# A change to a kernel

A Trainium2 kernel in raw Bass. Each change is traced through the code before it is run; then its result is given, and at the end why.

## The inputs

From the reference program:

~~~python
kernel_name = 'mk_sandwich_d1_jaxref_r4_2e9ffb'
_drawn_inputs = setup_inputs
def setup_inputs(seed: int=0):
    np.random.seed(seed)
    _w = jnp.asarray
    def _L0_attn_setup():
        import math
        import jax, jax.numpy as jnp
        import numpy as np
        N_HEADS = 16
        D_EMBED = 256
        key = jax.random.key(seed)
        ks = jax.random.split(key, 5)
        b, l, d = (2, 512, D_EMBED)
        return {'x': jax.random.normal(ks[0], (b, l, d), dtype=jnp.float32), 'w_in': jax.random.normal(ks[1], (3 * d, d), dtype=jnp.float32) * 0.02, 'b_in': jax.random.normal(ks[2], (3 * d,), dtype=jnp.float32) * 0.02, 'w_out': jax.random.normal(ks[3], (d, d), dtype=jnp.float32) * 0.02, 'b_out': jax.random.normal(ks[4], (d,), dtype=jnp.float32) * 0.02}
    _L0_attn_in = _L0_attn_setup()
    def _L0_ffn_setup():
        import jax, jax.numpy as jnp
        import numpy as np
        B, S, D, F, E, R = (4, 512, 256, 1024, 8, 4)
        key = jax.random.key(seed)
        ks = jax.random.split(key, 8)
        s_in = 1.0 / np.sqrt(D)
        s_ff = 1.0 / np.sqrt(F)
        return {'hidden_states': jax.random.normal(ks[0], (B, S, D), jnp.float32), 'gate_W': jax.random.normal(ks[1], (E, D), jnp.float32) * s_in, 'gate_b': jnp.zeros((E,), jnp.float32), 'wi_W': jax.random.normal(ks[2], (F, D), jnp.float32) * s_in, 'wi_b': jnp.zeros((F,), jnp.float32), 'wo_W': jax.random.normal(ks[3], (D, F), jnp.float32) * s_ff, 'wo_b': jnp.zeros((D,), jnp.float32), 'lora_A': jax.random.normal(ks[4], (E, R, D), jnp.float32) * s_in, 'lora_B': jax.random.normal(ks[5], (E, F, R), jnp.float32) * 0.02}
    _L0_ffn_in = _L0_ffn_setup()
    _d = {'L0_attn_x': _L0_attn_in['x'], 'L0_attn_w_in': _L0_attn_in['w_in'], 'L0_attn_b_in': _L0_attn_in['b_in'], 'L0_attn_w_out': _L0_attn_in['w_out'], 'L0_attn_b_out': _L0_attn_in['b_out'], 'L0_ffn_gate_W': _L0_ffn_in['gate_W'], 'L0_ffn_gate_b': _L0_ffn_in['gate_b'], 'L0_ffn_wi_W': _L0_ffn_in['wi_W'], 'L0_ffn_wi_b': _L0_ffn_in['wi_b'], 'L0_ffn_wo_W': _L0_ffn_in['wo_W'], 'L0_ffn_wo_b': _L0_ffn_in['wo_b'], 'L0_ffn_lora_A': _L0_ffn_in['lora_A'], 'L0_ffn_lora_B': _L0_ffn_in['lora_B']}
    _x0 = _d['L0_attn_x']
    _d['L0_attn_x'] = jax.random.normal(jax.random.fold_in(jax.random.key(seed), 1), (8, 512, 256), dtype=_x0.dtype)
    del _x0
    return _d
def setup_inputs(seed=0):
    import zlib
    import numpy as np
    out = dict(_drawn_inputs(seed))
    spreads = {'L0_ffn_gate_b': (0.0, 0.1), 'L0_ffn_wi_b': (0.0, 0.1), 'L0_ffn_wo_b': (0.0, 0.1)}
    factors = {}
    for name, (base, spread) in spreads.items():
        noise = np.random.default_rng([zlib.crc32(name.encode()), seed]).standard_normal(out[name].shape)
        drawn = base * np.exp(spread * noise) if base else spread * noise
        out[name] = jnp.asarray(drawn.astype(out[name].dtype))
    for name, factor in factors.items():
        out[name] = (out[name] * factor).astype(out[name].dtype)
    return out
~~~

## The kernel

This version passes the check below. Parts that the changes do not touch are left out, as marked.

~~~python
from contextlib import ExitStack
import numpy as np
import concourse.bass as bass
from concourse import mybir
F32 = mybir.dt.float32
F32R = mybir.dt.float32r
BF16 = mybir.dt.bfloat16
ALU = mybir.AluOpType
ACT = mybir.ActivationFunctionType
AX_X = mybir.AxisListType.X
B, L, D, H, F, E, R = 8, 512, 256, 16, 1024, 8, 4
NT = L // 128
EPS = 1e-5
PIECES = 5
XB = 4
PAIRS = 32
NS = 6
GATE_STEPS = 16
BV, BO, BW = slice(0, 256), slice(256, 512), slice(512, 768)
ALL, HALVES = (0, 1, 2, 3), ((0, 1), (2, 3))
def flat(ap):
    return ap.rearrange("p a b -> p (a b)")
def sandwich(nc, x, wqk, wv, bqk, wout, wgate, wi, lora, wib, wo, brows, bg, ident, out):
    with ExitStack() as ctx:
        def sb(name, shape, dt=F32):
            return ctx.enter_context(nc.sbuf_tensor(name, shape, dt))
        def sem(name):
            return ctx.enter_context(nc.semaphore(name))
        ps = [ctx.enter_context(nc.psum_tensor(f"ps{i}", [128, 512], F32)) for i in range(NS)]
        pu = [ctx.enter_context(nc.psum_tensor(f"pu{i}", [128, 512], F32)) for i in range(8 - NS)]
        xb = sb("xb", [128, XB, NT, D])
        xn = sb("xn", [128, NT, D])
        xnT = sb("xnT", [128, 2, 2, L], F32R)
        qk = sb("qk", [128, 4, 2, L], F32R)
        stack = sb("stack", [128, PIECES, 2, 2, L], F32R)
        vo = sb("vo", [128, 2, NT, D])
        oT = sb("oT", [128, 2, L])
        y = sb("y", [128, NT, D])
        y2 = sb("y2", [128, NT, D])
# ... lines 40 to 44 left out
        wi_r = sb("wi_r", [128, 2, 2, F], F32R)
        wo_r = sb("wo_r", [128, 2, 8, D], F32R)
        lb_r = sb("lb_r", [98, F], F32R)
        br_r = sb("br_r", [3, 768], BF16)
        wout_s = sb("wout_s", [128, 2, D])
        bqk_s = sb("bqk_s", [128, 4])
        wg_s = sb("wg_s", [128, 2, 40])
        bg_s = sb("bg_s", [40, 1])
        id_s = sb("id_s", [128, 128])
        ones_r = sb("ones_r", [3, 128], BF16)
        halves = sb("halves", [128, NT])
        w8 = sb("w8", [128, NT, E])
        nmax = sb("nmax", [128, 8])
# ... lines 58 to 70 left out
        wqk_st = flat(oT[:]).rearrange("p (c m) -> p c m", c=2)
        wv_st = y[:, 0:2, :]
        rows_st = flat(y2[0:1, 0:3, :])
        rest = y2[0:1, 3, :]
        rows23 = flat(vo[0:1, 0]).bitcast(BF16).rearrange("p (a b) -> p a b", a=2)
        wi_st = flat(vo[:, 1, :, :])
        wo_st = xb[:, 2:4].rearrange("p x t d -> p (x t d)").rearrange("p (f d) -> p f d", f=8)
        lst = flat(y2[0:98])
# ... lines 79 to 83 left out
        bg_loaded, wout_loaded, lora_loaded, rows_moved = sem("bg_l"), sem("wout_l"), sem("lora_l"), sem("rows_m")
        lora_moved = sem("lora_m")
        stacked = [sem(f"stacked{i}") for i in range(PIECES)]
        stored = [sem(f"stored{i}") for i in range(XB + 1)]
        const_set, rows_split = sem("const_set"), sem("rows_split")
        qk_split, v_split = sem("qk_split"), sem("v_split")
        late_high, late_low = sem("late_high"), sem("late_low")
        scored, maxed, exped = sem("scored"), sem("maxed"), sem("exped")
# ... lines 92 to 105 left out
        def tensor(e):
            turn = [0]
            def take(unit, signal, value):
                while turn[0] % len(banks) in filling:
                    turn[0] += 1
# ... lines 111 to 123 left out
            def pair(g):
                if g >= B * PAIRS:
                    return
                piece, t, c = g // 8, g % 8 // 2, g % 2
                if g % 8 == 0:
                    e.wait_ge(stacked[piece % PIECES], 128 * (piece // PIECES + 1))
                for p in range(2):
                    i = 2 * g + p
                    st = stack[64 * p:64 * p + 64, piece % PIECES]
                    if i >= NS:
                        e.wait_ge(exped, i - NS + 1)
                    e.matmul(ps[i % NS][:], st[:, 0, c, t * 128:(t + 1) * 128], st[:, 1, c, :], start=True,
                             stop=True).then_inc(scored, 1)
            def transposes(bank, src, c):
                for t in range(NT):
                    p = e.transpose(bank[:, t * 128:(t + 1) * 128], src[:, t, c * 128:(c + 1) * 128], id_s[:])
                return p
            def x_t(b, c):
                if here(b):
                    bank = banks[take(("xnT", b, c), xnT_low, 2 * b + c + 1)]
                    e.wait_ge(normed[0], 4 * b + 4)
                    transposes(bank, xn, c).then_inc(xnT_ps, 1)
            def q_k(b, m):
                if here(b):
                    bank = banks[take(("qk", b, m), qk_low, 4 * b + m + 1)]
                    if m == 0:
                        e.wait_ge(xnT_low, 2 * b + 2)
                    three(bank[:], lambda a, k: wqk_r[:, a, k, m * 128:(m + 1) * 128], lambda a, k: xnT[:, a, k, :],
                          (0, 1), True, True).then_inc(qk_ps, 1)
            def value(b, u):
                if here(b):
                    bank = banks[take(("v", b, u), v_here, 2 * b + u + 1)]
                    for k in range(2):
                        t = 2 * u + k
                        o = bank[:, k * 256:(k + 1) * 256]
                        three(o, lambda a, c: xnT[:, a, c, t * 128:(t + 1) * 128], lambda a, c: wv_r[:, a, c, :],
                              (0, 1), True, False)
                        p = e.matmul(o, ones_r[:], br_r[:, BV], start=False, stop=True)
                    p.then_inc(v_ps, 1)
            def o_t(b, c):
                if here(b):
                    bank = banks[take(("oT", b, c), oT_here, 2 * b + c + 1)]
                    e.wait_ge(scaled, 4 * b + 4)
                    transposes(bank, vo[:, b % 2], c).then_inc(oT_ps, 1)
            def project(b, u):
                if here(b):
                    bank = banks[take(("y", b, u), y_here, 2 * b + u + 1)]
                    e.wait_ge(oT_here, 2 * b + 2)
                    for k in range(2):
                        t = 2 * u + k
                        o = bank[:, k * 256:(k + 1) * 256]
                        for c in range(2):
                            e.matmul(o, oT[:, c, t * 128:(t + 1) * 128], wout_s[:, c, :], start=c == 0, stop=False)
                        p = e.matmul(o, ones_r[:], br_r[:, BO], start=False, stop=True)
                    p.then_inc(y_ps, 1)
            def y_t(b, c):
                if here(b):
                    bank = banks[take(("yT", b, c), yT_low, 2 * b + c + 1)]
                    e.wait_ge(normed[2], 4 * b + 4)
                    transposes(bank, y, c).then_inc(yT_ps, 1)
            def gate(b):
                if here(b):
                    bank = banks[take(("gate", b), gT_here, b + 1)]
                    e.wait_ge(yT_low, 2 * b + 2)
                    three(bank[0:40, :], lambda a, c: wg_r[:, a, c, :], lambda a, c: yT[:, a, c, :], (0, 1), True,
                          True).then_inc(gate_ps, 1)
            def gate_t(b):
                if here(b):
                    bank = banks[take(("gs", b), gated, GATE_STEPS * b + 1)]
                    e.wait_ge(gT_here, b + 1)
                    for t in range(NT):
                        p = e.transpose(bank[:, t * 40:(t + 1) * 40], gT[:, t * 128:(t + 1) * 128], id_s[0:40, 0:40])
                    p.then_inc(gs_ps, 1)
            def masked_t(b):
                if here(b):
                    bank = banks[take(("lt", b), lt_here, b + 1)]
                    e.wait_ge(gated, GATE_STEPS * b + GATE_STEPS)
                    for t in range(NT):
                        p = e.transpose(bank[0:98, t * 128:(t + 1) * 128], ms[:, t, :], id_s[:])
                    p.then_inc(lt_ps, 1)
            def f1(b, f):
                if here(b):
                    bank = banks[take(("f1", b, f), f1_low, 8 * b + f + 1)]
                    three(bank[:], lambda a, c: wi_r[:, a, c, f * 128:(f + 1) * 128], lambda a, c: yT[:, a, c, :],
                          (0, 1), True, False)
                    if f == 0:
                        e.wait_ge(lt_here, b + 1)
                    e.matmul(bank[:], lb_r[:, f * 128:(f + 1) * 128], lt_r[:], start=False, stop=True).then_inc(f1_ps, 1)
            def f2(b, t, part):
                if here(b):
                    u, k = divmod(t, 2)
# ... lines 215 to 228 left out
            e.wait_ge(qk_split, 5)
            q_k(0, 0), q_k(0, 1), q_k(0, 2), q_k(0, 3)
            e.wait_ge(v_split, 2)
            e.wait_ge(rows_moved, 32)
            e.wait_ge(const_set, 11)
            value(0, 0), value(0, 1)
            pair(0), pair(1)
            for b in range(B):
                def slot(s):
                    pair(PAIRS * b + s + 2)
                if b == 1:
                    e.wait_ge(wout_loaded, 16)
                    e.wait_ge(late_low, 11)
                    e.wait_ge(lora_moved, 16)
                slot(0), f1(b - 2, 5)
                slot(1), f1(b - 2, 6)
                slot(2), f1(b - 2, 7)
                slot(3), o_t(b - 1, 0)
                slot(4), o_t(b - 1, 1)
                slot(5), x_t(b + 1, 0)
                slot(6), project(b - 1, 0)
                slot(7), project(b - 1, 1)
                slot(8), x_t(b + 1, 1)
                slot(9), q_k(b + 1, 0)
                slot(10), q_k(b + 1, 1)
                slot(11), q_k(b + 1, 2)
                slot(12), q_k(b + 1, 3)
                slot(13), f2(b - 2, 0, 0)
                slot(14), f2(b - 2, 0, 1)
                slot(15), f2(b - 2, 1, 0)
                slot(16), f2(b - 2, 1, 1), y_t(b - 1, 0)
                slot(17)
                slot(18), y_t(b - 1, 1)
                slot(19), f2(b - 2, 2, 0)
                slot(20), gate(b - 1)
                slot(21), f2(b - 2, 2, 1)
                slot(22), gate_t(b - 1), f2(b - 2, 3, 0)
                slot(23), f2(b - 2, 3, 1)
                slot(24), value(b + 1, 0)
                slot(25), value(b + 1, 1)
                slot(26), masked_t(b - 1)
                slot(27), f1(b - 1, 0)
                slot(28), f1(b - 1, 1)
                slot(29), f1(b - 1, 2)
                slot(30), f1(b - 1, 3)
                slot(31), f1(b - 1, 4)
            b = B - 1
            f1(b - 1, 5), f1(b - 1, 6), f1(b - 1, 7)
            for bank in ps:
                held[len(banks)] = (exped, 2 * PAIRS * B)
                banks.append(bank)
# ... lines 280 to 289 left out
        def scalar(e):
            def pair(g):
                b, k = divmod(g, PAIRS)
                j, t, c = k // 8, k % 8 // 2, k % 2
                for p in range(2):
                    i = 2 * g + p
                    h = 8 * c + 2 * j + p
                    if b >= 2 and k == 0 and p == 0:
                        e.wait_ge(ratioed, 2 * (b - 2) + 2)
                    e.wait_ge(maxed, i + 1)
                    e.activation(ps[i % NS][:], ps[i % NS][:], ACT.Exp, bias=nmax[:, i % 8:i % 8 + 1],
                                 accum_out=ssum[:, b % 2, t, h:h + 1]).then_inc(exped, 1)
            def x_t(b, c):
                if here(b):
                    e.wait_ge(xnT_ps, 2 * b + c + 1)
                    e.activation(xnT[:, 0, c], bank_of["xnT", b, c][:], ACT.Copy).then_inc(xnT_high, 1)
            def q_k(b, m):
                if here(b):
                    if m == 0 and b:
                        for piece in range(4 * b - 4, 4 * b):
                            e.wait_ge(stacked[piece % PIECES], 128 * (piece // PIECES + 1))
                    e.wait_ge(qk_ps, 4 * b + m + 1)
                    e.activation(qk[:, m // 2 * 2, m % 2], bank_of["qk", b, m][:], ACT.Identity,
                                 bias=bqk_s[:, m:m + 1]).then_inc(qk_high, 1)
            def value(b, u):
                if here(b):
                    e.wait_ge(v_ps, 2 * b + u + 1)
                    e.activation(flat(vo[:, b % 2, 2 * u:2 * u + 2, :]), bank_of["v", b, u][:],
                                 ACT.Copy).then_inc(v_here, 1)
            def o_t(b, c):
                if here(b):
                    e.wait_ge(oT_ps, 2 * b + c + 1)
                    e.activation(oT[:, c, :], bank_of["oT", b, c][:], ACT.Copy).then_inc(oT_here, 1)
            def project(b, u):
                if here(b):
                    e.wait_ge(y_ps, 2 * b + u + 1)
                    e.activation(flat(y[:, 2 * u:2 * u + 2, :]), bank_of["y", b, u][:], ACT.Copy).then_inc(y_here, 1)
            def y_t(b, c):
                if here(b):
                    e.wait_ge(yT_ps, 2 * b + c + 1)
                    e.activation(yT[:, 0, c], bank_of["yT", b, c][:], ACT.Copy).then_inc(yT_high, 1)
            def gate(b):
                if here(b):
                    e.wait_ge(gate_ps, b + 1)
                    e.activation(gT, bank_of["gate", b][0:40, :], ACT.Identity, bias=bg_s[:, 0:1]).then_inc(gT_here, 1)
            def gate_exp(b):
                if here(b):
                    e.wait_ge(gated, GATE_STEPS * b + 3)
                    e.activation(g8[:, 1], g8[:, 0], ACT.Exp).then_inc(gate_exped, 1)
            def masked_t(b):
                if here(b):
                    e.wait_ge(lt_ps, b + 1)
                    e.activation(lt_r[:], bank_of["lt", b][0:98, :], ACT.Copy).then_inc(lt_here, 1)
            def f1(b, f):
                if here(b):
                    e.wait_ge(f1_ps, 8 * b + f + 1)
                    e.activation(inter[:, 0, f, :], bank_of["f1", b, f][:], ACT.Relu).then_inc(f1_high, 1)
            def f2(b, u):
                if here(b):
                    e.wait_ge(f2_ps, 2 * b + u + 1)
                    if b and u == 0:
                        e.wait_ge(added[3], 4 * b)
                    e.activation(flat(y2[:, 2 * u:2 * u + 2, :]), bank_of["f2", b, u][:], ACT.Copy).then_inc(y2_here, 1)
            def high(to, of, loaded, n):
                e.wait_ge(loaded, n)
                e.activation(to, of, ACT.Copy).then_inc(late_high, 1)
            def half(i):
                return slice(512 * i, 512 * i + 512)
# ... lines 358 to 360 left out
            e.wait_ge(bqk_loaded, 16)
            e.wait_ge(qk_split, 5)
            q_k(0, 0), q_k(0, 1), q_k(0, 2), q_k(0, 3)
            e.wait_ge(rows_moved, 32)
            value(0, 0), value(0, 1)
            for b in range(B):
                def slot(s):
                    pair(PAIRS * b + s)
                    if b == 0 and s == 0:
                        high(wg_r[:, 0], wg_s[:], wg_loaded, 16)
                    if b == 0 and 1 <= s < 5:
                        high(wo_r[:, 0, 2 * s - 2:2 * s], wo_st[:, 2 * s - 2:2 * s], wo_loaded, 16)
                    if b == 0 and 7 <= s < 9:
                        high(wi_r[:, 0, 1, half(s - 7)], wi_st[:, half(s - 7)], wi_loaded, 32)
                    if b == 0 and 15 <= s < 17:
                        high(lb_r[:, half(s - 15)], lst[:, half(s - 15)], lora_loaded, 32)
                if b == 1:
                    e.wait_ge(bg_loaded, 16)
                slot(0), f1(b - 2, 4)
                slot(1), f1(b - 2, 5)
                slot(2), f1(b - 2, 6)
                slot(3), f1(b - 2, 7)
                slot(4), o_t(b - 1, 0)
                slot(5), o_t(b - 1, 1)
                slot(6), x_t(b + 1, 0)
                slot(7), project(b - 1, 0)
                slot(8), project(b - 1, 1)
                slot(9), x_t(b + 1, 1)
                slot(10), q_k(b + 1, 0)
                slot(11), q_k(b + 1, 1)
                slot(12), q_k(b + 1, 2)
                slot(13), q_k(b + 1, 3)
                slot(14)
                slot(15)
                slot(16)
                slot(17), f2(b - 2, 0), y_t(b - 1, 0)
                slot(18)
                slot(19), y_t(b - 1, 1)
                slot(20)
                slot(21), gate(b - 1)
                slot(22)
                slot(23)
                slot(24), f2(b - 2, 1), gate_exp(b - 1)
                if b == 0:
                    e.wait_ge(late_low, 9)
                slot(25), value(b + 1, 0)
                slot(26), value(b + 1, 1)
                slot(27), masked_t(b - 1)
                slot(28), f1(b - 1, 0)
                slot(29), f1(b - 1, 1)
                slot(30), f1(b - 1, 2)
                slot(31), f1(b - 1, 3)
            b = B - 1
            for f in range(4, 8):
                f1(b - 1, f)
            o_t(b, 0), o_t(b, 1)
            project(b, 0), project(b, 1)
# ... lines 418 to 423 left out
        def vector(e):
            def pair(g):
                if g < B * PAIRS:
                    for i in (2 * g, 2 * g + 1):
                        e.wait_ge(scored, i + 1)
                        e.tensor_reduce(nmax[:, i % 8:i % 8 + 1], ps[i % NS][:], AX_X, ALU.max,
                                        negate=True).then_inc(maxed, 1)
            def low(to, bank, high, signal):
                e.tensor_tensor(to, bank[:], high.bitcast(F32), ALU.subtract).then_inc(signal, 1)
            def x_t(b, c):
                if here(b):
                    e.wait_ge(xnT_high, 2 * b + c + 1)
                    low(xnT[:, 1, c], bank_of["xnT", b, c], xnT[:, 0, c], xnT_low)
            def q_k(b, m):
                if here(b):
                    e.wait_ge(qk_high, 4 * b + m + 1)
                    e.scalar_tensor_tensor(qk[:, m // 2 * 2 + 1, m % 2], bank_of["qk", b, m][:], bqk_s[:, m:m + 1],
                                           qk[:, m // 2 * 2, m % 2].bitcast(F32), ALU.add,
                                           ALU.subtract).then_inc(qk_low, 1)
            def y_t(b, c):
                if here(b):
                    e.wait_ge(yT_high, 2 * b + c + 1)
                    low(yT[:, 1, c], bank_of["yT", b, c], yT[:, 0, c], yT_low)
            def f1(b, f):
                if here(b):
                    e.wait_ge(f1_high, 8 * b + f + 1)
                    e.scalar_tensor_tensor(inter[:, 1, f, :], bank_of["f1", b, f][:], 0.0,
                                           inter[:, 0, f, :].bitcast(F32), ALU.max, ALU.subtract).then_inc(f1_low, 1)
            def tile_stats(i, n, src, t):
                e.bn_stats(st6[n][:, t, :], src[:, t, :]).then_inc(stats[i], 1)
            def whole_stats(i, n, b, ts):
                e.wait_ge(stats[i], 8 * b + (4 if ts[0] else 0) + len(ts))
                for t in ts:
                    e.bn_aggr(mv[n][:, t, :], st6[n][:, t, :]).then_inc(stats[i], 1)
            def x_stats(b):
                if here(b):
                    e.wait_ge(x_loaded[b % XB], 16 * (b // XB + 1))
                    if b:
                        e.wait_ge(normed[0], 4 * b)
                    for t in ALL:
                        tile_stats(0, 0, xb[:, b % XB], t)
                    whole_stats(0, 0, b, ALL)
            def y_stats(b, ts=ALL):
                if here(b):
                    for t in ts:
                        if t % 2 == 0:
                            e.wait_ge(y_here, 2 * b + t // 2 + 1)
                        tile_stats(1, 1, y, t)
                    whole_stats(1, 1, b, ts)
            def sum_stats(b, ts=ALL):
                if here(b):
                    for t in ts:
                        e.wait_ge(added[1], 4 * b + t + 1)
                        tile_stats(2, 1, xb[:, b % XB], t)
                    whole_stats(2, 1, b, ts)
            def y2_stats(b, ts=ALL):
                if here(b):
                    for t in ts:
                        if t % 2 == 0:
                            e.wait_ge(y2_here, 2 * b + t // 2 + 1)
                        tile_stats(3, 2, y2, t)
                    whole_stats(3, 2, b, ts)
            def ratio(b):
                if here(b):
                    e.wait_ge(exped, 2 * PAIRS * (b + 1))
                    if b:
                        e.wait_ge(scaled, 4 * b)
                    e.reciprocal(srec[:], ssum[:, b % 2]).then_inc(ratioed, 1)
                    e.wait_ge(ratioed, 2 * b + 1)
                    e.tensor_tensor(sone[:], ssum[:, b % 2], srec[:], ALU.mult).then_inc(ratioed, 1)
            def wide(i):
                return g1[:, i, :].unsqueeze(2).to_broadcast([128, NT, E])
            def gate_1(b):
                if here(b):
                    n = GATE_STEPS * b
                    lg = gs[:, :, 0:8]
                    e.wait_ge(gs_ps, b + 1)
                    e.tensor_copy(flat(gs[:]), bank_of["gs", b][:, 0:160]).then_inc(gated, 1)
                    e.wait_ge(gated, n + 1)
                    e.tensor_reduce(g1[:, 0, :], lg, AX_X, ALU.max).then_inc(gated, 1)
                    e.wait_ge(gated, n + 2)
                    e.tensor_tensor(g8[:, 0], lg, wide(0), ALU.subtract).then_inc(gated, 1)
            def gate_2(b):
                if here(b):
                    n = GATE_STEPS * b
                    e.wait_ge(gate_exped, b + 1)
                    e.tensor_reduce(g1[:, 1, :], g8[:, 1], AX_X, ALU.add).then_inc(gated, 1)
                    e.wait_ge(gated, n + 4)
                    e.reciprocal(g1[:, 2, :], g1[:, 1, :]).then_inc(gated, 1)
                    e.wait_ge(gated, n + 5)
                    e.tensor_tensor(g8[:, 2], g8[:, 1], wide(2), ALU.mult).then_inc(gated, 1)
                    e.wait_ge(gated, n + 6)
                    e.tensor_reduce(g1[:, 3, :], g8[:, 2], AX_X, ALU.max).then_inc(gated, 1)
            def gate_3(b):
                if here(b):
                    n = GATE_STEPS * b
                    e.wait_ge(gated, n + 7)
                    e.tensor_tensor(g8[:, 3], g8[:, 2], wide(3), ALU.is_equal).then_inc(gated, 1)
                    e.wait_ge(gated, n + 8)
                    e.tensor_tensor(g8[:, 4], g8[:, 3], w8[:], ALU.mult).then_inc(gated, 1)
                    e.wait_ge(gated, n + 9)
                    e.tensor_reduce(g1[:, 4, :], g8[:, 4], AX_X, ALU.max).then_inc(gated, 1)
                    e.wait_ge(gated, n + 10)
                    e.tensor_tensor(g8[:, 5], g8[:, 4], wide(4), ALU.is_equal).then_inc(gated, 1)
            def gate_4(b):
                if here(b):
                    n = GATE_STEPS * b
                    mlf = ml[:].rearrange("p t e r -> p t (e r)")
                    e.wait_ge(gated, n + 11)
                    e.tensor_tensor(ml[:], gs[:, :, 8:40].rearrange("p t (e r) -> p t e r", e=E),
                                    g8[:, 5].unsqueeze(3).to_broadcast([128, NT, E, R]), ALU.mult).then_inc(gated, 1)
                    e.wait_ge(gated, n + 12)
                    e.tensor_copy(mh[:], mlf).then_inc(gated, 1)
                    if b:
                        e.wait_ge(lt_ps, b)
                    e.wait_ge(gated, n + 13)
                    for k in range(2):
                        e.tensor_copy(ms[:, :, 32 * k:32 * k + 32], mh[:].bitcast(F32)).then_inc(gated, 1)
                    e.tensor_tensor(ms[:, :, 64:96], mlf, mh[:].bitcast(F32), ALU.subtract).then_inc(gated, 1)
            def norm(i, n, dst, src, b, ts):
                e.wait_ge(rstd[i], 3 * b + 3 if ts[0] == 0 else 3 * b + 6)
                for t in ts:
# ... lines 546 to 551 left out
            def late(to, whole, high, n):
                e.wait_ge(late_high, n)
                e.tensor_tensor(to, whole, high.bitcast(F32), ALU.subtract).then_inc(late_low, 1)
            def half(i):
                return slice(512 * i, 512 * i + 512)
            x_stats(0)
            e.wait_ge(wqk_loaded, 16)
            for i, (lo, hi, k) in enumerate(((0, 256, 0.25), (256, 512, 1.0))):
                e.tensor_scalar(wqk_r[:, 0, :, lo:hi], wqk_st[:, :, lo:hi], k, None, ALU.mult).then_inc(qk_split, 1)
                e.wait_ge(qk_split, 2 * i + 1)
                e.scalar_tensor_tensor(wqk_r[:, 1, :, lo:hi], wqk_st[:, :, lo:hi], k,
                                       wqk_r[:, 0, :, lo:hi].bitcast(F32), ALU.mult, ALU.subtract).then_inc(qk_split, 1)
            e.wait_ge(bqk_loaded, 16)
            e.tensor_scalar(bqk_s[:, 0:2], bqk_s[:, 0:2], 0.25, None, ALU.mult).then_inc(qk_split, 1)
# ... lines 566 to 569 left out
            e.wait_ge(v_split, 1)
            e.tensor_tensor(wv_r[:, 1], wv_st, wv_r[:, 0].bitcast(F32), ALU.subtract).then_inc(v_split, 1)
            q_k(0, 0), q_k(0, 1), q_k(0, 2), q_k(0, 3)
            for i in range(2):
                late(wi_r[:, 1, 0, half(i)], wi_st[:, half(i)], wi_r[:, 0, 0, half(i)], i + 1)
            pair(0)
            for b in range(B):
                def slot(s):
# ... lines 578 to 586 left out
                    if b == 0 and s == 17:
                        e.wait_ge(late_high, 11)
                        e.tensor_tensor(rl, lst[96:97], lb_r[96:97].bitcast(F32), ALU.subtract).then_inc(late_low, 1)
                    if b == 0 and s == 18:
                        e.tensor_tensor(lb_r[32:64], lst[32:64], lb_r[32:64].bitcast(F32),
                                        ALU.subtract).then_inc(late_low, 1)
                f1(b - 2, 3), slot(0), ratio(b - 1)
                f1(b - 2, 4), slot(1), x_stats(b + 1)
                f1(b - 2, 5), slot(2)
                f1(b - 2, 6), slot(3)
                f1(b - 2, 7), slot(4)
                slot(5)
                slot(6)
                x_t(b + 1, 0), slot(7)
                slot(8), y_stats(b - 1)
                slot(9)
                x_t(b + 1, 1), slot(10)
                q_k(b + 1, 0), slot(11)
                q_k(b + 1, 1), slot(12)
                q_k(b + 1, 2), slot(13), sum_stats(b - 1)
                q_k(b + 1, 3), slot(14)
                slot(15)
                slot(16)
                slot(17)
                y_t(b - 1, 0), slot(18)
                slot(19)
                y_t(b - 1, 1), slot(20)
                slot(21)
                slot(22)
                slot(23), gate_1(b - 1)
                slot(24)
                gate_2(b - 1), slot(25), gate_3(b - 1)
                gate_4(b - 1), slot(26), y2_stats(b - 2)
                slot(27)
                slot(28)
                f1(b - 1, 0), slot(29)
                f1(b - 1, 1), slot(30)
                f1(b - 1, 2), slot(31)
            b = B - 1
            f1(b - 1, 3)
            ratio(b)
            for f in range(4, 8):
                f1(b - 1, f)
            y_stats(b, HALVES[0]), y_stats(b, HALVES[1])
            for ts in HALVES:
# ... lines 632 to 643 left out
        def pool(e):
            def spread(i, n, b, ts=ALL):
# ... lines 646 to 652 left out
                return k + 3
            def norm(i, n, dst, src, b):
                e.wait_ge(rstd[i], spread(i, n, b))
                for t in ALL:
# ... lines 657 to 662 left out
            def x_norm(b):
                if here(b):
                    if b:
                        e.wait_ge(xnT_ps, 2 * b)
                    norm(0, 0, xn, xb[:, b % XB], b)
# ... lines 668 to 681 left out
            def y2_norm(b):
                if here(b):
                    norm(3, 2, y2, y2, b), add(3, y2, b)
            e.memset(ones_r[:], 1.0).then_inc(const_set, 1)
            e.memset(halves[:], -0.5).then_inc(const_set, 1)
            for i in range(E):
                e.memset(w8[:, :, i:i + 1], float(E - i)).then_inc(const_set, 1)
            e.memset(ms[:, :, 96:98], 1.0).then_inc(const_set, 1)
            e.wait_ge(const_set, 11)
            x_norm(0)
            e.wait_ge(rows_loaded, 16)
            for i in range(3):
                n = slice(256 * i, 256 * i + 256)
                e.tensor_copy(br_r[0:1, n], rows_st[:, n]).then_inc(rows_split, 1)
                e.wait_ge(rows_split, 4 * i + 1)
                e.tensor_tensor(rest, rows_st[:, n], br_r[0:1, n], ALU.subtract).then_inc(rows_split, 1)
                e.wait_ge(rows_split, 4 * i + 2)
                e.tensor_copy(rows23[:, 0, n], rest).then_inc(rows_split, 1)
                e.wait_ge(rows_split, 4 * i + 3)
                e.tensor_tensor(rows23[:, 1, n], rest, rows23[:, 0, n], ALU.subtract).then_inc(rows_split, 1)
                e.wait_ge(rows_split, 4 * i + 4)
            for b in range(B):
                scale(b - 1)
                x_norm(b + 1)
# ... lines 706 to 716 left out
        def sync(e):
            def load_x(b):
                if here(b):
                    if b >= XB:
                        e.wait_ge(stored[b % XB], 16 * (b // XB))
                    e.dma_start(xb[:, b % XB], x[b].rearrange("(t p) d -> p t d", p=128)).then_inc(x_loaded[b % XB], 16)
            def stacks(b, j):
                if here(b):
                    piece = 4 * b + j
                    ring = piece % PIECES
                    e.wait_ge(qk_low, 4 * b + 4)
                    if piece >= PIECES:
                        e.wait_ge(scored, 16 * (piece - PIECES) + 16)
                    for p in range(2):
                        for t in range(4):
                            qa, ka, s = t // 2, 2 + t % 2, 2 * j + p
                            dst = stack[64 * p + t:64 * p + 64:4, ring].rearrange("p q c l -> p q (c l)")
                            src = qk[s:128:8, qa:ka + 1:ka - qa].rearrange("p q c l -> p q (c l)")
                            e.dma_start(dst.bitcast(F32), src.bitcast(F32)).then_inc(stacked[ring], 16)
            def store(b):
                if here(b):
                    e.wait_ge(added[3], 4 * b + 4)
                    e.dma_start(out[b].rearrange("(t p) d -> p t d", p=128), xb[:, b % XB]).then_inc(stored[b % XB], 16)
# ... lines 740 to 743 left out
            e.dma_start(wv_st, wv).then_inc(wv_loaded, 16)
            e.dma_start(rows_st, brows).then_inc(rows_loaded, 16)
            load_x(1)
            e.dma_start(wo_st, wo).then_inc(wo_loaded, 16)
            e.dma_start(wi_st, wi[:, 0, :]).then_inc(wi_loaded, 16)
            e.dma_start(wg_s[:], wgate).then_inc(wg_loaded, 16)
            e.dma_start(bg_s[:], bg).then_inc(bg_loaded, 16)
            e.dma_start(wout_s[:], wout).then_inc(wout_loaded, 16)
            e.wait_ge(rows_split, 12)
            for i in range(2):
                e.dma_start(br_r[i + 1:i + 2, :], rows23[:, i, 0:768]).then_inc(rows_moved, 16)
            stacks(0, 0)
            e.wait_ge(late_low, 2)
            e.dma_start(wi_st, wi[:, 1, :]).then_inc(wi_loaded, 16)
            e.dma_start(lst[0:96], lora).then_inc(lora_loaded, 16)
            e.dma_start(lst[96:98], wib).then_inc(lora_loaded, 16)
            stacks(0, 1), stacks(0, 2), stacks(0, 3)
            e.wait_ge(late_low, 7)
            load_x(2), load_x(3)
            e.wait_ge(late_low, 11)
            e.dma_start(lb_r[97:98].bitcast(F32), rl.bitcast(F32)).then_inc(lora_moved, 16)
            for b in range(B):
                stacks(b + 1, 0), stacks(b + 1, 1), stacks(b + 1, 2), stacks(b + 1, 3)
                store(b - 2), load_x(b + 2 if b >= 2 else B)
            store(B - 2)
            b = B - 1
            for i, (t, n) in enumerate(((2, slice(0, 2)), (4, slice(2, 4)))):
                e.wait_ge(added[3], 4 * b + t)
# ... lines 772 to 778 left out
        def _(e):
            tensor(e)
# ... lines 781 to 792 left out
def kernel(L0_attn_x, L0_attn_w_in, L0_attn_b_in, L0_attn_w_out, L0_attn_b_out, L0_ffn_gate_W, L0_ffn_gate_b,
# ... lines 794 to 823 left out
    for name, a in ins.items():
        a = np.ascontiguousarray(a)
        arrays["in_" + name] = a
        aps.append(nc.dram_tensor("in_" + name, a.shape, mybir.dt.from_np(a.dtype), kind="ExternalInput").ap())
    aps.append(nc.dram_tensor("out_y", (B, L, D), F32, kind="ExternalOutput").ap())
# ... lines 829 to 832 left out
~~~

## The check

Each version is built for the chip and then run in the instruction-level simulator with its race detector on. The run must end, and the outputs must be finite and agree with the reference within bounds. A version can fail by a data race, a semaphore race, a deadlock, NaN or inf, wrong values, a read of memory that it has not written, or a refusal by the build. The simulator fills memory that was never written with NaN and refuses most reads of bytes that still belong to an earlier tile.

## Change 1, to the kernel above

~~~diff
--- before.py
+++ after.py
@@ -4,18 +4,18 @@
 from concourse import mybir
 F32 = mybir.dt.float32
 F32R = mybir.dt.float32r
-BF16 = mybir.dt.bfloat16
 ALU = mybir.AluOpType
 ACT = mybir.ActivationFunctionType
 AX_X = mybir.AxisListType.X
 B, L, D, H, F, E, R = 8, 512, 256, 16, 1024, 8, 4
 NT = L // 128
 EPS = 1e-5
-PIECES = 5
+PIECES = 3
 XB = 4
 PAIRS = 32
 NS = 6
 GATE_STEPS = 16
+CONSTS = 12
 BV, BO, BW = slice(0, 256), slice(256, 512), slice(512, 768)
 ALL, HALVES = (0, 1, 2, 3), ((0, 1), (2, 3))
 def flat(ap):
@@ -32,7 +32,7 @@
         xn = sb("xn", [128, NT, D])
         xnT = sb("xnT", [128, 2, 2, L], F32R)
         qk = sb("qk", [128, 4, 2, L], F32R)
-        stack = sb("stack", [128, PIECES, 2, 2, L], F32R)
+        stack = sb("stack", [128, PIECES, 3, 2, L], F32R)
         vo = sb("vo", [128, 2, NT, D])
         oT = sb("oT", [128, 2, L])
         y = sb("y", [128, NT, D])
@@ -45,13 +45,13 @@
         wi_r = sb("wi_r", [128, 2, 2, F], F32R)
         wo_r = sb("wo_r", [128, 2, 8, D], F32R)
         lb_r = sb("lb_r", [98, F], F32R)
-        br_r = sb("br_r", [3, 768], BF16)
+        br_r = sb("br_r", [128, 768], F32R)
         wout_s = sb("wout_s", [128, 2, D])
         bqk_s = sb("bqk_s", [128, 4])
         wg_s = sb("wg_s", [128, 2, 40])
         bg_s = sb("bg_s", [40, 1])
         id_s = sb("id_s", [128, 128])
-        ones_r = sb("ones_r", [3, 128], BF16)
+        ones_r = sb("ones_r", [128, 128], F32R)
         halves = sb("halves", [128, NT])
         w8 = sb("w8", [128, NT, E])
         nmax = sb("nmax", [128, 8])
@@ -71,8 +71,7 @@
         wqk_st = flat(oT[:]).rearrange("p (c m) -> p c m", c=2)
         wv_st = y[:, 0:2, :]
         rows_st = flat(y2[0:1, 0:3, :])
-        rest = y2[0:1, 3, :]
-        rows23 = flat(vo[0:1, 0]).bitcast(BF16).rearrange("p (a b) -> p a b", a=2)
+        rows_low = flat(vo[0:1, 0])[:, 0:768].bitcast(F32R)
         wi_st = flat(vo[:, 1, :, :])
         wo_st = xb[:, 2:4].rearrange("p x t d -> p (x t d)").rearrange("p (f d) -> p f d", f=8)
         lst = flat(y2[0:98])
@@ -85,7 +84,7 @@
         lora_moved = sem("lora_m")
         stacked = [sem(f"stacked{i}") for i in range(PIECES)]
         stored = [sem(f"stored{i}") for i in range(XB + 1)]
-        const_set, rows_split = sem("const_set"), sem("rows_split")
+        const_set, rows_split, zeroed = sem("const_set"), sem("rows_split"), sem("zeroed")
         qk_split, v_split = sem("qk_split"), sem("v_split")
         late_high, late_low = sem("late_high"), sem("late_low")
         scored, maxed, exped = sem("scored"), sem("maxed"), sem("exped")
@@ -129,10 +128,10 @@
                     e.wait_ge(stacked[piece % PIECES], 128 * (piece // PIECES + 1))
                 for p in range(2):
                     i = 2 * g + p
-                    st = stack[64 * p:64 * p + 64, piece % PIECES]
                     if i >= NS:
                         e.wait_ge(exped, i - NS + 1)
-                    e.matmul(ps[i % NS][:], st[:, 0, c, t * 128:(t + 1) * 128], st[:, 1, c, :], start=True,
+                    st = stack[:, piece % PIECES]
+                    e.matmul(ps[i % NS][:], st[:, 1 - p, c, t * 128:(t + 1) * 128], st[:, 2, c, :], start=True,
                              stop=True).then_inc(scored, 1)
             def transposes(bank, src, c):
                 for t in range(NT):
@@ -229,9 +228,10 @@
             e.wait_ge(qk_split, 5)
             q_k(0, 0), q_k(0, 1), q_k(0, 2), q_k(0, 3)
             e.wait_ge(v_split, 2)
-            e.wait_ge(rows_moved, 32)
-            e.wait_ge(const_set, 11)
+            e.wait_ge(rows_moved, 16)
+            e.wait_ge(const_set, CONSTS)
             value(0, 0), value(0, 1)
+            e.wait_ge(zeroed, 2 * PIECES)
             pair(0), pair(1)
             for b in range(B):
                 def slot(s):
@@ -240,40 +240,41 @@
                     e.wait_ge(wout_loaded, 16)
                     e.wait_ge(late_low, 11)
                     e.wait_ge(lora_moved, 16)
-                slot(0), f1(b - 2, 5)
-                slot(1), f1(b - 2, 6)
-                slot(2), f1(b - 2, 7)
-                slot(3), o_t(b - 1, 0)
-                slot(4), o_t(b - 1, 1)
+                slot(0), f1(b - 2, 3)
+                slot(1), f1(b - 2, 4)
+                slot(2), f1(b - 2, 5)
+                slot(3), o_t(b - 1, 0), o_t(b - 1, 1)
+                slot(4), f1(b - 2, 6)
                 slot(5), x_t(b + 1, 0)
                 slot(6), project(b - 1, 0)
                 slot(7), project(b - 1, 1)
                 slot(8), x_t(b + 1, 1)
-                slot(9), q_k(b + 1, 0)
-                slot(10), q_k(b + 1, 1)
-                slot(11), q_k(b + 1, 2)
-                slot(12), q_k(b + 1, 3)
-                slot(13), f2(b - 2, 0, 0)
-                slot(14), f2(b - 2, 0, 1)
-                slot(15), f2(b - 2, 1, 0)
-                slot(16), f2(b - 2, 1, 1), y_t(b - 1, 0)
-                slot(17)
-                slot(18), y_t(b - 1, 1)
-                slot(19), f2(b - 2, 2, 0)
-                slot(20), gate(b - 1)
-                slot(21), f2(b - 2, 2, 1)
-                slot(22), gate_t(b - 1), f2(b - 2, 3, 0)
-                slot(23), f2(b - 2, 3, 1)
-                slot(24), value(b + 1, 0)
-                slot(25), value(b + 1, 1)
-                slot(26), masked_t(b - 1)
-                slot(27), f1(b - 1, 0)
-                slot(28), f1(b - 1, 1)
-                slot(29), f1(b - 1, 2)
-                slot(30), f1(b - 1, 3)
-                slot(31), f1(b - 1, 4)
+                slot(9), f1(b - 2, 7)
+                slot(10)
+                slot(11), f2(b - 2, 0, 0)
+                slot(12), f2(b - 2, 0, 1)
+                slot(13), q_k(b + 1, 0)
+                slot(14), q_k(b + 1, 1)
+                slot(15), q_k(b + 1, 2)
+                slot(16), q_k(b + 1, 3)
+                slot(17), f2(b - 2, 1, 0), y_t(b - 1, 0)
+                slot(18), f2(b - 2, 1, 1)
+                slot(19), y_t(b - 1, 1)
+                slot(20), f2(b - 2, 2, 0)
+                slot(21), gate(b - 1)
+                slot(22), f2(b - 2, 2, 1)
+                slot(23), gate_t(b - 1), f2(b - 2, 3, 0)
+                slot(24), f2(b - 2, 3, 1)
+                slot(25), value(b + 1, 0)
+                slot(26), value(b + 1, 1)
+                slot(27)
+                slot(28), masked_t(b - 1)
+                slot(29), f1(b - 1, 0)
+                slot(30), f1(b - 1, 1)
+                slot(31), f1(b - 1, 2)
             b = B - 1
-            f1(b - 1, 5), f1(b - 1, 6), f1(b - 1, 7)
+            for f in range(3, 8):
+                f1(b - 1, f)
             for bank in ps:
                 held[len(banks)] = (exped, 2 * PAIRS * B)
                 banks.append(bank)
@@ -361,7 +362,7 @@
             e.wait_ge(bqk_loaded, 16)
             e.wait_ge(qk_split, 5)
             q_k(0, 0), q_k(0, 1), q_k(0, 2), q_k(0, 3)
-            e.wait_ge(rows_moved, 32)
+            e.wait_ge(rows_moved, 16)
             value(0, 0), value(0, 1)
             for b in range(B):
                 def slot(s):
@@ -376,42 +377,42 @@
                         high(lb_r[:, half(s - 15)], lst[:, half(s - 15)], lora_loaded, 32)
                 if b == 1:
                     e.wait_ge(bg_loaded, 16)
-                slot(0), f1(b - 2, 4)
-                slot(1), f1(b - 2, 5)
-                slot(2), f1(b - 2, 6)
-                slot(3), f1(b - 2, 7)
-                slot(4), o_t(b - 1, 0)
-                slot(5), o_t(b - 1, 1)
+                slot(0), f1(b - 2, 2)
+                slot(1), f1(b - 2, 3)
+                slot(2), f1(b - 2, 4)
+                slot(3), f1(b - 2, 5)
+                slot(4), o_t(b - 1, 0), o_t(b - 1, 1)
+                slot(5), f1(b - 2, 6)
                 slot(6), x_t(b + 1, 0)
                 slot(7), project(b - 1, 0)
                 slot(8), project(b - 1, 1)
                 slot(9), x_t(b + 1, 1)
-                slot(10), q_k(b + 1, 0)
-                slot(11), q_k(b + 1, 1)
-                slot(12), q_k(b + 1, 2)
-                slot(13), q_k(b + 1, 3)
-                slot(14)
-                slot(15)
-                slot(16)
-                slot(17), f2(b - 2, 0), y_t(b - 1, 0)
-                slot(18)
-                slot(19), y_t(b - 1, 1)
-                slot(20)
-                slot(21), gate(b - 1)
-                slot(22)
+                slot(10), f1(b - 2, 7)
+                slot(11)
+                slot(12)
+                slot(13)
+                slot(14), q_k(b + 1, 0)
+                slot(15), q_k(b + 1, 1)
+                slot(16), q_k(b + 1, 2)
+                slot(17), q_k(b + 1, 3)
+                slot(18), y_t(b - 1, 0)
+                slot(19), f2(b - 2, 0)
+                slot(20), y_t(b - 1, 1)
+                slot(21)
+                slot(22), gate(b - 1)
                 slot(23)
-                slot(24), f2(b - 2, 1), gate_exp(b - 1)
+                slot(24)
+                slot(25), f2(b - 2, 1), gate_exp(b - 1)
                 if b == 0:
                     e.wait_ge(late_low, 9)
-                slot(25), value(b + 1, 0)
-                slot(26), value(b + 1, 1)
-                slot(27), masked_t(b - 1)
-                slot(28), f1(b - 1, 0)
-                slot(29), f1(b - 1, 1)
-                slot(30), f1(b - 1, 2)
-                slot(31), f1(b - 1, 3)
+                slot(26), value(b + 1, 0)
+                slot(27), value(b + 1, 1)
+                slot(28)
+                slot(29), masked_t(b - 1)
+                slot(30), f1(b - 1, 0)
+                slot(31), f1(b - 1, 1)
             b = B - 1
-            for f in range(4, 8):
+            for f in range(2, 8):
                 f1(b - 1, f)
             o_t(b, 0), o_t(b, 1)
             project(b, 0), project(b, 1)
@@ -554,6 +555,9 @@
                 e.tensor_tensor(to, whole, high.bitcast(F32), ALU.subtract).then_inc(late_low, 1)
             def half(i):
                 return slice(512 * i, 512 * i + 512)
+            for i in range(PIECES):
+                e.memset(flat(stack[0:64, i, 0]).bitcast(F32), 0.0).then_inc(zeroed, 1)
+                e.memset(flat(stack[64:128, i, 1]).bitcast(F32), 0.0).then_inc(zeroed, 1)
             x_stats(0)
             e.wait_ge(wqk_loaded, 16)
             for i, (lo, hi, k) in enumerate(((0, 256, 0.25), (256, 512, 1.0))):
@@ -590,42 +594,42 @@
                     if b == 0 and s == 18:
                         e.tensor_tensor(lb_r[32:64], lst[32:64], lb_r[32:64].bitcast(F32),
                                         ALU.subtract).then_inc(late_low, 1)
-                f1(b - 2, 3), slot(0), ratio(b - 1)
-                f1(b - 2, 4), slot(1), x_stats(b + 1)
-                f1(b - 2, 5), slot(2)
-                f1(b - 2, 6), slot(3)
-                f1(b - 2, 7), slot(4)
+                f1(b - 2, 1), slot(0), ratio(b - 1)
+                f1(b - 2, 2), slot(1), x_stats(b + 1)
+                f1(b - 2, 3), slot(2)
+                f1(b - 2, 4), slot(3)
+                f1(b - 2, 5), slot(4)
                 slot(5)
-                slot(6)
+                f1(b - 2, 6), slot(6)
                 x_t(b + 1, 0), slot(7)
-                slot(8), y_stats(b - 1)
-                slot(9)
+                slot(8)
+                y_stats(b - 1), slot(9)
                 x_t(b + 1, 1), slot(10)
-                q_k(b + 1, 0), slot(11)
-                q_k(b + 1, 1), slot(12)
-                q_k(b + 1, 2), slot(13), sum_stats(b - 1)
-                q_k(b + 1, 3), slot(14)
-                slot(15)
-                slot(16)
-                slot(17)
-                y_t(b - 1, 0), slot(18)
-                slot(19)
-                y_t(b - 1, 1), slot(20)
-                slot(21)
+                f1(b - 2, 7), slot(11)
+                slot(12)
+                slot(13)
+                sum_stats(b - 1), slot(14)
+                q_k(b + 1, 0), slot(15)
+                q_k(b + 1, 1), slot(16)
+                q_k(b + 1, 2), slot(17)
+                q_k(b + 1, 3), slot(18)
+                y_t(b - 1, 0), slot(19)
+                slot(20)
+                y_t(b - 1, 1), slot(21)
                 slot(22)
-                slot(23), gate_1(b - 1)
-                slot(24)
-                gate_2(b - 1), slot(25), gate_3(b - 1)
-                gate_4(b - 1), slot(26), y2_stats(b - 2)
-                slot(27)
+                slot(23)
+                slot(24), gate_1(b - 1)
+                slot(25)
+                gate_2(b - 1), slot(26), gate_3(b - 1)
+                gate_4(b - 1), slot(27), y2_stats(b - 2)
                 slot(28)
-                f1(b - 1, 0), slot(29)
-                f1(b - 1, 1), slot(30)
-                f1(b - 1, 2), slot(31)
+                slot(29)
+                slot(30)
+                f1(b - 1, 0), slot(31)
             b = B - 1
-            f1(b - 1, 3)
+            f1(b - 1, 1)
             ratio(b)
-            for f in range(4, 8):
+            for f in range(2, 8):
                 f1(b - 1, f)
             y_stats(b, HALVES[0]), y_stats(b, HALVES[1])
             for ts in HALVES:
@@ -682,24 +686,21 @@
             def y2_norm(b):
                 if here(b):
                     norm(3, 2, y2, y2, b), add(3, y2, b)
-            e.memset(ones_r[:], 1.0).then_inc(const_set, 1)
+            e.memset(ones_r[:].bitcast(F32), 1.0).then_inc(const_set, 1)
+            e.memset(br_r[:].bitcast(F32), 0.0).then_inc(const_set, 1)
             e.memset(halves[:], -0.5).then_inc(const_set, 1)
             for i in range(E):
                 e.memset(w8[:, :, i:i + 1], float(E - i)).then_inc(const_set, 1)
             e.memset(ms[:, :, 96:98], 1.0).then_inc(const_set, 1)
-            e.wait_ge(const_set, 11)
+            e.wait_ge(const_set, CONSTS)
             x_norm(0)
             e.wait_ge(rows_loaded, 16)
             for i in range(3):
                 n = slice(256 * i, 256 * i + 256)
                 e.tensor_copy(br_r[0:1, n], rows_st[:, n]).then_inc(rows_split, 1)
-                e.wait_ge(rows_split, 4 * i + 1)
-                e.tensor_tensor(rest, rows_st[:, n], br_r[0:1, n], ALU.subtract).then_inc(rows_split, 1)
-                e.wait_ge(rows_split, 4 * i + 2)
-                e.tensor_copy(rows23[:, 0, n], rest).then_inc(rows_split, 1)
-                e.wait_ge(rows_split, 4 * i + 3)
-                e.tensor_tensor(rows23[:, 1, n], rest, rows23[:, 0, n], ALU.subtract).then_inc(rows_split, 1)
-                e.wait_ge(rows_split, 4 * i + 4)
+                e.wait_ge(rows_split, 2 * i + 1)
+                e.tensor_tensor(rows_low[:, n], rows_st[:, n], br_r[0:1, n].bitcast(F32),
+                                ALU.subtract).then_inc(rows_split, 1)
             for b in range(B):
                 scale(b - 1)
                 x_norm(b + 1)
@@ -730,7 +731,8 @@
                     for p in range(2):
                         for t in range(4):
                             qa, ka, s = t // 2, 2 + t % 2, 2 * j + p
-                            dst = stack[64 * p + t:64 * p + 64:4, ring].rearrange("p q c l -> p q (c l)")
+                            dst = stack[64 * p + t:64 * p + 64:4, ring, 1 - p:3:1 + p].rearrange(
+                                "p q c l -> p q (c l)")
                             src = qk[s:128:8, qa:ka + 1:ka - qa].rearrange("p q c l -> p q (c l)")
                             e.dma_start(dst.bitcast(F32), src.bitcast(F32)).then_inc(stacked[ring], 16)
             def store(b):
@@ -749,9 +751,8 @@
             e.dma_start(wg_s[:], wgate).then_inc(wg_loaded, 16)
             e.dma_start(bg_s[:], bg).then_inc(bg_loaded, 16)
             e.dma_start(wout_s[:], wout).then_inc(wout_loaded, 16)
-            e.wait_ge(rows_split, 12)
-            for i in range(2):
-                e.dma_start(br_r[i + 1:i + 2, :], rows23[:, i, 0:768]).then_inc(rows_moved, 16)
+            e.wait_ge(rows_split, 6)
+            e.dma_start(br_r[1:2].bitcast(F32), rows_low.bitcast(F32)).then_inc(rows_moved, 16)
             stacks(0, 0)
             e.wait_ge(late_low, 2)
             e.dma_start(wi_st, wi[:, 1, :]).then_inc(wi_loaded, 16)
~~~

### Trace

1. The diff, in order.
- Constants: `BF16` goes, `PIECES` 5 to 3, `CONSTS = 12` is new.
- `stack` becomes `[128, PIECES, 3, 2, L]`. `br_r` and `ones_r` become 128-row F32R.
- `rest` and `rows23` become `rows_low` in `vo[0:1, 0]`. Semaphore `zeroed` is new.
- Tensor `pair`: K is 128, stationary plane `1 - p`, moving plane 2.
- Tensor, scalar, vector: waits on `rows_moved` 16, `CONSTS` and `zeroed`, and a new unit order over the slots.
- Vector: six memsets of `stack` halves. Pool: memset of `br_r`, a two-term row split.
- Sync: new `dst` planes in `stacks`, one row DMA after `rows_split` 6. The final loop of sync is unchanged.

2. Space and names. `stack` goes from 5·2·2·512·4 = 40960 B to 3·3·2·512·4 = 36864 B. `br_r` grows by 1536 B and `ones_r` by 256 B, so the sum shrinks by 2304 B. No printed line still uses `BF16`; unprinted declarations cannot be checked.

3. Do the zero planes meet the data planes? The slice `1 - p:3:1 + p` gives planes 1,2 for p=0 (partitions 0..63) and planes 0,2 for p=1 (partitions 64..127). The memsets cover plane 0 on 0..63 and plane 1 on 64..127, so they are disjoint from every DMA and persist. For p=0 the matmul reads plane 1: q above, zeros below. Plane 2 holds k in both halves. `e.wait_ge(stacked[piece % PIECES], 128 * (piece // PIECES + 1))` covers all 8 DMAs of a piece, and `e.wait_ge(zeroed, 2 * PIECES)` = 6 covers the six memsets. The scores match the old 64-row product.

4. Are the bias rows complete? `const_set` counts ones, br_r, halves, 8 of w8, and ms: 12, equal to `CONSTS`. Pool waits for 12 before writing row 0. Waits of 1, 3, 5 on `rows_split` precede each subtraction and each needs all earlier increments. Sync waits for 6, then moves row 1. Tensor waits for `rows_moved` 16 and `const_set` 12, so rows 0 and 1 hold high and low parts and rows 2..127 hold zeros. Scalar waits for `rows_moved` before `value(0, 0)` overwrites `vo`. `lst` overwrites `rows_st` only later on sync, after `rows_split` 6. This closes.

5. Can the new unit order clobber `yT`, `inter` or `lt_r`? `f1(b - 2, 7)` is at tensor slot 9 and `y_t(b - 1, 0)` at 17; scalar writes `yT` after `yT_ps`, which follows those matmuls. The Trainium skill states that matmuls complete in program order. `f2(b - 2, 3, 1)` at 24 precedes `f1(b - 1, 0)` at 29, so `inter` is free. `masked_t` at 28 follows all `f1(b - 2)`. These close.

6. Can the two `pu` banks cycle badly in the new order? Samples: `o_t(b - 1, 1)` at slot 3 needs `f1(b - 2, 5)` drained; vector does that before its slot 4, after a pair that tensor issued at slot 2. `q_k(b + 1, 1)` at slot 14 needs `qk_low` of m=0, done before vector slot 15, after pair 15, issued at slot 13. `y_t(b - 1, 1)` at 19 may need `f2` u=0, drained after scalar slot 19, pair 19, issued at slot 17. No cycle shows here; the bodies of `take` and `f2` are partly left out.

7. Does a ring of 3 still serve sync's order? The wait is `e.wait_ge(scored, 16 * (piece - PIECES) + 16)`. A piece supplies 8 pairs, 16 matmuls, so reuse is safe against overwriting. First trips: piece 3 in the prologue needs `scored` 16, batch 0's first eight pairs. With x(1) already requested, `x_stats(1)` does not depend on this wait. Pieces 4 to 7, in trip b=0, need 32, 48, 64, 80; the last lies in batch 1, but x(2) and x(3) are issued before that loop.

8. Trip b=2 of sync issues `stacks(3, 0)` to `stacks(3, 3)`, then `store(0)`, then `load_x(4)`, since `load_x(b + 2 if b >= 2 else B)` gives 4. `stacks(3, 3)` is piece 15 and waits for `scored` >= 16·12 + 16 = 208. Batch 3 starts at matmul 192, so this needs pairs 96..103. With `PIECES` 5 the value was 176, inside batch 2. What does batch 3 need from `load_x(4)`?

9. Vector at b=3 runs `f1(b - 2, 2), slot(1), x_stats(b + 1)`. `x_stats(4)` starts with `e.wait_ge(x_loaded[b % XB], 16 * (b // XB + 1))`: `x_loaded[0]` >= 32. Only `load_x(4)` brings the second 16. The body of vector's `slot` is partly left out, but `pair(0)` runs before the loop and 32 slots follow per batch, so slot s carries pair 32b + s + 1. Before `x_stats(4)` vector has thus done pairs through 98, and `maxed` is 198.

10. Scalar waits for `maxed` i + 1 before each exp, so `exped` stops at 198. Tensor waits for `exped` i − 6 + 1 before matmul i, so the largest possible i has i − 5 <= 198: i = 203, and `scored` stops at 204. That is below 208. Sync cannot pass `stacks(3, 3)`, `load_x(4)` is never issued, vector never leaves `x_stats(4)`, and `maxed` stays at 198. The cycle is closed: sync → tensor → scalar → vector → sync. No timing avoids it, since each bound is a count.

11. Could an unseen line break it? Sync lines 740 to 743 come before the initial loads. A load of x(4) there would overwrite `xb[:, 0]` before batch 0 is done, and `load_x(4)` itself waits for `stored[0]`, whose store is issued in this same trip b=2. The printed order stands.

12. Ranking. The planes, bias rows and buffer reuse traced here close, and no earlier failure was found in batches 0 to 2. The shorter ring moves the wait ahead of `load_x(4)` into batch 3, where vector needs that load after slot 1. The forecast is a hang there, on every schedule.

Verdict before the run: it deadlocks (chance of passing: 3 in 100).

### Result

The version deadlocked.

~~~text
DeadlockException: Deadlock detected!
simulate(): machine quiescent with 47 timeline(s) still parked — deadlock:
  core 0 I-1085: parked on SemWait { wait: SyncWait { sync_type: semaphore, id: 155, ant_name: Some("f1_low"), wait_mode: sem_ge_imm, wait_value: Some(12), wait_reg: None }, receive_overhead_ns: 29 }
  core 0 I-4079: parked on SemWait { wait: SyncWait { sync_type: semaphore, id: 133, ant_name: Some("maxed"), wait_mode: sem_ge_imm, wait_value: Some(199), wait_reg: None }, receive_overhead_ns: 8 }
[cut]
~~~

## Trying a fix

Steps 8 to 10 found it: `maxed` 199 is scalar's wait for matmul 198, and `stacks(3, 3)` blocks `load_x(4)`. `f1_low` 12 fits tensor's `f1(1, 5)`, holding `scored` at 202, below step 10's bound; likely, as `take` is partly unprinted. The list is cut.

~~~diff
--- before.py
+++ after.py
@@ -765,6 +765,7 @@
             e.dma_start(lb_r[97:98].bitcast(F32), rl.bitcast(F32)).then_inc(lora_moved, 16)
             for b in range(B):
-                stacks(b + 1, 0), stacks(b + 1, 1), stacks(b + 1, 2), stacks(b + 1, 3)
+                stacks(b + 1, 0), stacks(b + 1, 1), stacks(b + 1, 2)
                 store(b - 2), load_x(b + 2 if b >= 2 else B)
+                stacks(b + 1, 3)
             store(B - 2)
             b = B - 1
~~~

Before the load, sync now waits for at most `scored` 64b + 64, which batch b supplies without x(b + 2). `stacks(b + 1, 3)` waits for 64b + 80, reached at tensor slot 5, before scalar's `q_k(b + 2, 0)` at slot 14 needs that piece. The new risk is `added[3]` ahead of this piece; `y2_stats(b - 2)` runs in batch b, but pool's order is partly unprinted. Batches after 3 are untested, so a hidden fault remains possible. Chance of passing: 88 in 100.

The patched version passed the check.

The run confirms that the hang is gone and that all eight batches finish with correct outputs; the patched version was not run on a chip. The patch cures the fault: the load no longer stands behind a count from the next batch. It adds an order: `stacks(b + 1, 3)` now also comes after the wait for `added[3]` in `store(b - 2)` and, from b = 2 on, where `load_x(b + 2)` loads a batch, after its wait for `stored`. The link to `take` in the try was a guess at left-out lines.

## Why change 1 failed

A wait must not need increments that lie behind it in the cycle; the rule comes from the code, where sync issues its work in order. Before the change, five pieces made the last reuse wait ahead of `load_x(4)` ask for 176, inside batch 2, and nothing in batch 2 needs x(4). A chip would hang too; the Trainium skill's page on debugging hangs names unsatisfiable semaphore waits as a cause.

The trace in hindsight. Steps 8 to 10 decided it, and the 208 and the 198 hold. Step 10 is false in "`scored` stops at 204": that is only the ceiling set by `exped`. Tensor has issued matmuls through pair 100, so the count is 202, likely because it parks in `take`. The link from tensor through scalar to vector is then not the binding one: vector itself withholds `f1_low`. The conclusion stands, since both values are below 208. Step 6 rested on left-out parts of `take` and `f2`, step 9 on a left-out part of vector's `slot`, step 11 on unseen lines of sync. The deadlock supports the slot count of step 9. The pass of the patched version supports steps 3 to 6, whose lines it leaves as they were.

To carry over. When a ring of pieces gets shorter, recompute the reuse wait of every piece queued ahead of a load on the same issuing engine, and compare it with how far the others get before they need that load.
